# A change to a kernel

A Trainium2 kernel in raw Bass. Each change is traced through the code before it is run; then its result is given, and at the end why.

## The inputs

From the reference program:

~~~python
kernel_name = 'mk_vit_tower_d2_tok_img1024_r4_897436'
~~~

The reference program's inputs, by name, type and shape:

~~~text
x: float32 [32, 3, 96, 96]
L0_tok_W_lin: float32 [256, 768]
L0_tok_b_lin: float32 [256]
L0_tok_class_token: float32 [1, 1, 256]
L0_tok_position_embeddings: float32 [1, 37, 256]
L0_attn_cond_in_W: float32 [256, 128]
L0_attn_rot_theta: float32 [64]
L0_attn_cond_norm_w: float32 [128]
L0_attn_delta_W: float32 [128, 784]
L0_attn_qkv_ramp_logit: float32 [3, 256]
L0_attn_beta_ramp_logit: float32 [16]
L0_attn_ctrl_W: float32 [256, 1056]
L0_attn_ctrl_b: float32 [1056]
L0_attn_q_conv_w: float32 [256, 4]
L0_attn_k_conv_w: float32 [256, 4]
L0_attn_v_conv_w: float32 [256, 4]
L0_attn_out_norm_w: float32 [16]
L0_attn_out_proj_W: float32 [256, 256]
L0_attn_out_proj_b: float32 [256]
L0_ffn_w1: float32 [1024, 256]
L0_ffn_conv_w: float32 [1024, 1, 3]
L0_ffn_conv_b: float32 [1024]
L0_ffn_w2: float32 [256, 1024]
L1_attn_Wq: float32 [16, 16, 256]
L1_attn_bq: float32 [16, 16]
L1_attn_Wk: float32 [16, 16, 256]
L1_attn_bk: float32 [16, 16]
L1_attn_Wv: float32 [16, 16, 256]
L1_attn_bv: float32 [16, 16]
L1_ffn_gate_w: float32 [32, 256]
L1_ffn_gate_bias: float32 [32]
L1_ffn_w_gate: float32 [32, 128, 256]
L1_ffn_w_up: float32 [32, 128, 256]
L1_ffn_w_down: float32 [32, 256, 128]
L1_ffn_sh_gate: float32 [256, 256]
L1_ffn_sh_up: float32 [256, 256]
L1_ffn_sh_down: float32 [256, 256]
~~~

## The kernel

This version passes the check below. Parts that the changes do not touch are left out, as marked.

~~~python
from contextlib import ExitStack
import numpy as np
import concourse.bass as bass
from concourse import mybir
F32, F16, BF16 = mybir.dt.float32, mybir.dt.float16, mybir.dt.bfloat16
ALU = mybir.AluOpType
ACT = mybir.ActivationFunctionType
AX = mybir.AxisListType.X
B, S, D, H = 32, 37, 256, 16
DH = D // H
T = B * S
NP = S - 1
FK = 3 * 16 * 16 // 128
NCH = 4
BC = B // NCH
CH = BC * S
HG, HJ = 4, 4
BW = 128
HID = 1024
FC = HID // 128
NE, NX = 32, 34
NT = (T + 127) // 128
TP = NT * 128
LAST = T - (NT - 1) * 128
BP = B // 2
HALF = T // 2
HT = (HALF + 127) // 128
LEAD = 6
MAGIC = 12582912.0
NEG = -1.0e30
WS = 256.0
AS = 16.0
TWO_PI_HI, TWO_PI_LO = 6.28125, 0.0019353071795864769
SMALL = {}
# ... lines 35 to 39 left out
NSMALL = _at
EVENTS = (
# ... lines 42 to 47 left out
    + [f"ln{i}_{k}" for i in range(1, 5) for k in ("sq", "rec", "xh", "xl")]
    + ["states", "csq", "crec", "chh", "chl", "dbh", "dbl"]
    + ["conv", "post", "qksq", "qkrec", "kqh", "kql", "vh", "vl"]
    + ["decay", "km", "u", "later", "added", "prodq", "o", "qcol", "qadded", "ocopy", "oread",
       "osq", "oms", "ors", "on", "ogh", "ogl"]
    + ["wsum", "wq", "xabs", "am1", "mx1_tok", "xq", "fy", "fconv", "sil", "fabs", "am2", "mx2_tok", "scaled", "hq", "taps"]
    + ["pad1", "qk1h", "qk1l", "v1h", "km1", "psub", "pexp", "pth"]
    + ["combine", "shared_one", "whi", "wsc", "wlo", "gu", "silu", "t1", "a", "ah", "al", "dn", "res"]
)
def plan_tiles():
    place, count = {}, {"act": 0, "dve": 0, "oq": 0}
    def add(key, who):
        count[who] += 1
        place[key] = (len(place), who, count[who])
    def norm(name):
        for q in range(NCH):
            add((name, "m", q), "dve")
        add((name, "v"), "act")
        for q in range(NCH):
            add((name, "r", q), "dve")
# ... lines 68 to 96 left out
                add(("A", j, c, n), "act")
        for n in range(7):
            add(("AT", j, n), "dve")
    for g in range(1, len(GROUPS)):
        place[("W", g)] = (len(place), "sub", GROUPS[g][0])
    for g in QGROUPS:
        add(("oq", g), "oq")
    add(("ws",), "dve")
# ... lines 105 to 109 left out
    def token_max(name):
        for n in range(3):
            add((name, "t", n), "dve")
        for n in range(3):
            add((name, "r", n), "act")
        for n in range(3):
            add((name, "m", n), "act")
# ... lines 117 to 149 left out
        add(("hR", n), "act")
    return place
GROUPS = [(t, min(t + 8, S)) for t in range(0, S, 8)]
QGROUPS = [4]
OPARTS = [0, 32, S]
QROWS = GROUPS[QGROUPS[0]][0]
RING, QRING, QLAG = 6, 4, 3
FORDER = [("f1", 0)] + [x for f in range(1, FC, 2) for x in
                        [("f1", f)] + ([("f1", f + 1)] if f + 1 < FC else []) + [("fc", f)]]
SCALED = (2, 4, 6)
SSPLIT = [3, 3, 3, 3, 3, 1]
PROBE = {"s1": ("op", 1, NCH - 1), "s2": ("f2", 1, NCH - 1), "s3": ("OT", 7)}
ASPLIT = [6, 6, 5, 5, 5, 5]
ASTART = [sum(ASPLIT[:i]) for i in range(len(ASPLIT))]
def tower(nc, a, out, probe=None):
    place = plan_tiles()
    order = list(place)
    with ExitStack() as ctx:
        def sb(name, shape, dt=F32):
            return ctx.enter_context(nc.sbuf_tensor(name, shape, dt))
        def sem(name):
            return ctx.enter_context(nc.semaphore(name))
        ev = {name: sem(name) for name in EVENTS}
        own = {e: sem("own_" + e) for e in ("act", "dve", "pool")}
        filled = {"act": sem("filled_act"), "dve": sem("filled_dve")}
        emptied = {"act": sem("emptied_act"), "dve": sem("emptied_dve"), "sub": ev["u"], "oq": ev["oread"]}
        psum = ctx.enter_context(nc.psum_tensor("psum", [128, 8, 512], F32))
        banks = [psum[:, i] for i in range(8)]
        def bank(key):
            return banks[place[key][0] % 8]
        def who(key):
            return place[key][1]
        def nth(key):
            return place[key][2]
        def full(eng, key):
            eng.wait_ge(filled[who(key)], nth(key))
        hT = sb("hT", [128, 2, T])
        xh = sb("xh", [128, 2, TP], F16)
        xl = sb("xl", [128, 2, TP], F16)
        ident = sb("ident", [128, 128])
# ... lines 190 to 198 left out
        ARENA = 44800
        arena = sb("arena", [128, ARENA])
        def carve(at, *shape, dt=F32, parts=128):
            n = int(np.prod(shape))
            words = n if dt == F32 else (n + 1) // 2
            assert at + words <= ARENA, (at, words)
            v = arena[0:parts, at:at + words]
            if dt != F32:
                v = v.bitcast(dt)
            names = "abcde"[:len(shape)]
            return v.rearrange(f"p ({' '.join(names)}) -> p {' '.join(names)}",
                               **{k: s for k, s in zip(names[1:], shape[1:])}) if len(shape) > 1 else v
        def sm(name, i=0, rows=slice(0, 128)):
            return small[rows, SMALL[name][0] + i:SMALL[name][0] + i + 1]
        def after(eng, key):
            eng.wait_ge(emptied[who(key)], nth(key))
        def cols(q, n=CH):
            return slice(q * n, (q + 1) * n)
        def seq(v):
            return v.rearrange("p (b s) -> p b s", s=S)
# ... lines 219 to 224 left out
        LN_AT = 34100
# ... lines 226 to 265 left out
        vl = carve(39264, 2, T, dt=F16)
        gb = carve(40448, 2, HJ, S)
        AB = carve(19100, HJ, 2, S, S)
        bvt = carve(11840, S, HJ, DH)
        ASB = carve(0, 2, S, 128, parts=74)
        KM = carve(30052, 2, B, 2, S, dt=F16)
        KML = carve(9472, 2, B, 2, S, dt=F16)
        ring = carve(0, RING, 512)
        inner = carve(3072, 7 * HJ * DH)
        qring = carve(8064, QRING, 320)
        prodq = carve(3968, 2, HJ * DH * QROWS)
        o = carve(9472, S, HJ, DH)
        osq = carve(30052, S, HJ, DH)
        oms = carve(15008, 2, S * HJ)
        gate = carve(40744, 2, T)
# ... lines 281 to 283 left out
        w1raw = carve(33340, 2, HID)
        w2raw = carve(35388, FC, D)
# ... lines 286 to 295 left out
        wsum = carve(18948, 4)
        wabs = carve(30052, 2048)
# ... lines 298 to 311 left out
        P_ = carve(14528, 2, BP, HG, 64)
# ... lines 313 to 319 left out
        WH = carve(0, NX // 2, 2, 3, D, dt=F16)
        WL = carve(13056, NX // 2, 2, 3, D, dt=F16)
# ... lines 322 to 324 left out
        t1 = carve(30016, HALF)
# ... lines 326 to 328 left out
        LG = 34352
# ... lines 330 to 348 left out
        comb_dram = nc.dram_tensor("comb", [NX // 2, 2, 2, HALF], F32).ap()
        def added_by(s_, g):
            return sum(len(GROUPS) - 1 - x // 8 for x in range(s_)) + g - s_ // 8
        def q_columns(s_):
            return [g for g in QGROUPS if s_ < GROUPS[g][1]]
        def column(eng, dst, kind, s_, t0, t1):
            w = t1 - t0
            a_ = AB[:, :, kind, t0:t1, s_].rearrange("p j t -> p t j").unsqueeze(3).to_broadcast([128, w, HJ, DH])
            u = bvt[:, s_].unsqueeze(1).to_broadcast([128, w, HJ, DH])
            return eng.tensor_tensor(dst[:, 0:w * HJ * DH].rearrange("p (t j v) -> p t j v", j=HJ, v=DH), a_, u,
                                     ALU.mult)
        block = ctx.enter_context(nc.Block())
        GATE_UP, ACC = 3, 0
        out_rows = out.rearrange("b s d -> (b s) d")
        def half_tiles(hf):
            return [(i, hf * HALF + 128 * i, min(128, HALF - 128 * i)) for i in range(HT)]
        def moe_sp(sp):
            def weights(i, s_):
                sp.dma_start(wraw[:, s_], a["wmoe"][i, s_]).then_inc(ev[f"wraw{s_}"], 16)
            def combine(hf, i, s_):
                sp.dma_start(cb_[:, s_], comb_dram[i, s_, hf:hf + 1].partition_broadcast(128)).then_inc(
                    ev[f"comb{s_}"], 16)
# ... lines 371 to 379 left out
            for hf in range(2):
                base = NX * hf
                for s_ in range(2):
                    if hf:
                        sp.wait_ge(ev["t1"], base - 1 + s_)
                    combine(hf, 0, s_)
                if hf == 0:
                    with sp.Fori(0, (NX - LEAD - 2) // 2) as i:
                        for s_ in range(2):
                            sp.wait_ge(ev["t1"], i * 2 + (s_ + 1))
                            combine(hf, i + 1, s_)
                            sp.wait_ge(ev["wlo"], i * 2 + (s_ + LEAD + 1))
# ... lines 392 to 409 left out
            def low(i, s_):
                return pool.tensor_tensor(WL[:, i, s_], wraw[:, s_], WH[:, i, s_], ALU.subtract)
# ... lines 412 to 419 left out
            def high(i, s_, count):
                act.wait_ge(ev[f"wraw{s_}"], count)
                act.activation(WH[:, i, s_], wraw[:, s_], ACT.Copy, scale=WS).then_inc(ev["whi"], 1)
                act.activation(wraw[:, s_], wraw[:, s_], ACT.Copy, scale=WS).then_inc(ev["wsc"], 1)
# ... lines 424 to 445 left out
            def turn(e2, s_, first, loop):
                act.wait_ge(ev["gu"], e2 + (s_ + 1))
                if not first or s_:
                    act.wait_ge(ev["a"], e2 + s_)
                act.activation(sg.rearrange("p (c t) -> p c t", c=2), psum[:, GATE_UP:GATE_UP + 2, 0:CH], ACT.Silu,
                               scale=1.0 / WS).then_inc(ev["silu"], 1)
                if not first:
                    act.wait_ge(ev["dn"], e2 + (s_ - 1))
                act.wait_ge(ev["a"], e2 + (s_ + 1))
                act.activation(ah[:, s_], t1, ACT.Copy).then_inc(ev["ah"], 1)
# ... lines 456 to 578 left out
            def down(hf, i, s_, e2, start=False, stop=False):
                pe.wait_ge(ev["al"], e2 + (s_ + 1))
                for t, _, m in half_tiles(0):
                    dst = psum[0:m, ACC + t // 2, (t % 2) * D:(t % 2) * D + D]
                    lo, hi = al[:, s_, 128 * t:128 * t + m], ah[:, s_, 128 * t:128 * t + m]
                    pe.matmul(dst, hi, WH[:, i, s_, 2], start=start and t % 2 == 0, stop=False, skip_group_check=True)
                    pe.matmul(dst, hi, WL[:, i, s_, 2], start=False, stop=False, skip_group_check=True)
                    ins = pe.matmul(dst, lo, WH[:, i, s_, 2], start=False, stop=stop, skip_group_check=True)
                ins.then_inc(ev["dn"], 1)
# ... lines 588 to 602 left out
            def load(dst, src, name):
                sp.dma_start(dst, src).then_inc(ev[name], 16)
# ... lines 605 to 631 left out
        def _(pool):
            chain = [0]
            def link(ins, hold=True):
                chain[0] += 1
                ins.then_inc(own["pool"], 1)
                if hold:
                    pool.wait_ge(own["pool"], chain[0])
            link(pool.memset(ident[:], 1.0))
            link(pool.affine_select(out=ident[:], in_=ident[:], pattern=[[-1, 128]], compare_op=ALU.is_equal, fill=0.0,
                                 base=0, channel_multiplier=1))
            link(pool.tensor_copy(identh[:], ident[:]))
            link(pool.memset(mean_ones[:], 1.0 / D))
            link(pool.memset(spread[:], 1.0 / 32))
            link(pool.memset(hm[:], 1.0))
            link(pool.affine_select(out=hm[:], in_=hm[:], pattern=[[-16, 8]], compare_op=ALU.is_ge, fill=0.0, base=0,
# ... lines 647 to 682 left out
            for j in range(HJ):
                bt = gb[:, 1, j, :].unsqueeze(2).to_broadcast([128, S, S])
                pool.tensor_tensor(AB[:, j, 0], dq[:, j], bt, ALU.mult).then_inc(ev["decay"], 1)
                pool.wait_ge(ev["decay"], j + 1)
            after(pool, ("AT", HJ - 1, 6))
            m = 0
            for s_ in range(S):
                if s_:
                    pool.wait_ge(ev["u"], s_)
                if s_ < QROWS:
                    if s_ >= 2:
                        pool.wait_ge(ev["o"], s_ - 1)
                    w = s_ + 1
                    dst = prodq[:, s_ % 2, 0:HJ * DH * w].rearrange("p (s j v) -> p s j v", j=HJ, v=DH)
                    aq = AB[:, :, 1, s_, 0:w].rearrange("p j s -> p s j").unsqueeze(3).to_broadcast([128, w, HJ, DH])
                    pool.tensor_tensor(dst, aq, bvt[:, 0:w], ALU.mult).then_inc(
                        ev["prodq"], 1)
                for g in q_columns(s_):
                    if m >= QRING:
                        pool.wait_ge(ev["qadded"], m - QRING + 1)
                    column(pool, qring[:, m % QRING], 1, s_, max(s_, GROUPS[g][0]), GROUPS[g][1]).then_inc(
                        ev["qcol"], 1)
                    m += 1
            after(pool, ("op", 1, NCH - 1))
            for i in range(FC // 2):
                for k in range(3):
# ... lines 709 to 724 left out
        def _(act):
            chain = [0]
            def link(ins, hold=True):
                chain[0] += 1
                ins.then_inc(own["act"], 1)
                if hold:
                    act.wait_ge(own["act"], chain[0])
            def norm(name, split=True):
                for q in range(NCH):
                    after(act, (name, "m", q))
                    act.activation(sq[:, :, cols(q)], xc[:, :, cols(q)], ACT.Square).then_inc(ev[name + "_sq"], 1)
                full(act, (name, "v"))
                act.activation(sd, bank((name, "v"))[:, 0:CH], ACT.Sqrt, bias=eps[:, 0:1]).then_inc(emptied["act"], 1)
                for q in range(NCH):
                    after(act, (name, "r", q))
                    if split:
                        act.activation(xh[:, :, cols(q)], xc[:, :, cols(q)], ACT.Copy).then_inc(ev[name + "_xh"], 1)
            act.wait_ge(ev["l_wlin"], 16)
            act.activation(wlinh, wlin, ACT.Copy).then_inc(ev["wlinh"], 1)
            for q in range(NCH):
                act.wait_ge(ev[f"l_x{q}"], 16)
# ... lines 746 to 782 left out
            def through_silu(m):
                act.wait_ge(ev["conv"], m + 1)
                act.activation(post[:, m], acc[:, m % 2], ACT.Silu).then_inc(ev["post"], 1)
                act.wait_ge(ev["post"], m + 1)
                if m < 4:
                    act.activation(squares[:, m], post[:, m], ACT.Square).then_inc(ev["qksq"], 1)
                else:
                    act.activation(vh[:, m - 4], post[:, m], ACT.Copy).then_inc(ev["vh"], 1)
            act.wait_ge(ev["ln1_xl"], NCH)
            for m in range(6):
# ... lines 793 to 809 left out
            for m in range(4):
                after(act, ("n2r", m, NCH - 1))
                act.activation(kqh[:, m % 2, :, 1 - m // 2, :], seq(post[:, m]), ACT.Copy).then_inc(ev["kqh"], 1)
            for j in range(HJ):
                if j == 0:
# ... lines 815 to 818 left out
                for c in range(2):
                    for n in range(len(ASPLIT)):
                        full(act, ("A", j, c, n))
                        b0, nb = ASTART[n], ASPLIT[n]
                        src = bank(("A", j, c, n))[0:74, 0:nb * 74].rearrange("p (b g s) -> p g b s", b=nb, g=2)
                        dst = ASB[:, j % 2].rearrange("p s (g b) -> p g b s", g=HG)[:, 2 * c:2 * c + 2, b0:b0 + nb, :]
                        act.activation(dst, src, ACT.Copy).then_inc(emptied["act"], 1)
            for i, w in ((0, w1raw), (1, w2raw)):
                act.wait_ge(ev["l_w1"], 32)
                act.activation(wabs, w.rearrange("p a b -> p (a b)"), ACT.Abs,
                                        accum_out=wsum[:, i:i + 1]).then_inc(ev["wsum"], 1)
                act.wait_ge(ev["wsum"], i + 1)
            act.wait_ge(ev["o"], QROWS)
            act.activation(osq[:, 0:QROWS], o[:, 0:QROWS], ACT.Square).then_inc(ev["osq"], 1)
            for i, g in enumerate(QGROUPS):
                t0, t1 = GROUPS[g]
                act.wait_ge(ev["qadded"], sum(len(q_columns(x)) for x in range(t1)) - (len(q_columns(t1 - 1)) - 1))
                src = bank(("oq", g))[:, 0:64 * (t1 - t0)].rearrange("p (t j v) -> p t j v", j=HJ, v=DH)
                act.activation(o[:, t0:t1], src, ACT.Copy).then_inc(ev["ocopy"], 1)
                act.activation(osq[:, t0:t1], src, ACT.Square).then_inc(ev["oread"], 1)
            for i in range(2):
                act.wait_ge(ev["oms"], i + 1)
                act.activation(oms[:, 1, OPARTS[i] * HJ:OPARTS[i + 1] * HJ], oms[:, 0, OPARTS[i] * HJ:OPARTS[i + 1] * HJ],
                               ACT.Sqrt, scale=1.0 / DH, bias=eps[:, 1:2]).then_inc(ev["ors"], 1)
            after(act, ("oT", 9))
            for q in range(NCH):
                act.activation(ogh[:, :, cols(q)], og[:, :, cols(q)], ACT.Copy).then_inc(ev["ogh"], 1)
            def token_max(name):
                for kind, dst in (("r", rcb), ("m", mxb)):
                    for n in range(3):
                        w = min(512, T - 512 * n)
                        full(act, (name, kind, n))
                        act.activation(dst[:, 512 * n:512 * n + w], bank((name, kind, n))[:, 0:w], ACT.Copy).then_inc(emptied["act"], 1)
            norm("ln2", split=False)
            act.activation(sq, xc, ACT.Abs).then_inc(ev["xabs"], 1)
            token_max("mx1")
            for f in range(0, FC, 2):
# ... lines 856 to 907 left out
        def _(dve):
            chain = [0]
            def link(ins, hold=True):
                chain[0] += 1
                ins.then_inc(own["dve"], 1)
                if hold:
                    dve.wait_ge(own["dve"], chain[0])
# ... lines 915 to 936 left out
            def low_images(q):
                dve.wait_ge(ev["xth"], q + 1)
                dve.tensor_tensor(xtl[:, :, cols(q, n)], xraw[:, :, cols(q, n)], xth[:, :, cols(q, n)],
                                           ALU.subtract).then_inc(ev["xtl"], 1)
                dve.wait_ge(ev["xtl"], q + 1)
# ... lines 942 to 958 left out
            def tok_evac(q):
                for c in range(2):
                    full(dve, ("tok", c, q))
                    pc = small[:, pos0 + c * S + 1:pos0 + (c + 1) * S]
                    dve.tensor_tensor(seq(hT[:, c])[:, q * BC:(q + 1) * BC, 1:S],
                                              bank(("tok", c, q))[:, 0:n].rearrange("p (b s) -> p b s", s=NP),
                                              pc.unsqueeze(1).to_broadcast([128, BC, NP]), ALU.add).then_inc(emptied["dve"], 1)
                    after(dve, ("tok", c, q))
# ... lines 967 to 988 left out
            def by_pos(x):
                return x.unsqueeze(1).to_broadcast([128, B, S])
# ... lines 991 to 1035 left out
            def low_qk(m):
                dve.wait_ge(ev["kqh"], m + 1)
                kq = 1 - m // 2
                dve.tensor_tensor(kql[:, m % 2, :, kq, :], seq(post[:, m]), kqh[:, m % 2, :, kq, :],
                                           ALU.subtract).then_inc(ev["kql"], 1)
# ... lines 1041 to 1051 left out
            for n_ in range(5):
# ... lines 1053 to 1055 left out
                dve.tensor_tensor(bvt[:, t0:t0 + nt], bank(("vT", n_))[:, 0:nt * 64].rearrange(
                    "p (t j v) -> p t j v", j=HJ, v=DH), beta, ALU.mult).then_inc(emptied["dve"], 1)
                after(dve, ("vT", n_))
            def mask_keys(j):
                if j:
                    full(dve, ("A", j - 1, 1, len(ASPLIT) - 1))
                for c in range(2):
                    for g_ in range(2):
# ... lines 1064 to 1066 left out
                        if c and g_:
                            ins.then_inc(ev["km"], 1)
                            dve.wait_ge(ev["km"], j + 1)
                        else:
                            link(ins, hold=False)
            dve.wait_ge(ev["vl"], 2)
            mask_keys(0)
            for j in range(HJ):
                if j + 1 < HJ:
                    mask_keys(j + 1)
                for n_ in range(7):
                    s0, ns = 6 * n_, min(6, S - 6 * n_)
                    full(dve, ("AT", j, n_))
                    dve.wait_ge(ev["decay"], j + 1)
                    dst = AB[:, j, :, :, s0:s0 + ns].rearrange("p i t s -> p s i t")
                    dve.tensor_tensor(dst, bank(("AT", j, n_))[:, 0:ns * 74].rearrange(
# ... lines 1083 to 1085 left out
            def reduce_o(t):
                dve.wait_ge(ev["prodq"], t + 1)
                w = t + 1
                dve.tensor_reduce(o[:, t], prodq[:, t % 2, 0:HJ * DH * w].rearrange(
                    "p (s j v) -> p j v s", j=HJ, v=DH), AX, ALU.add).then_inc(ev["o"], 1)
            n_ = 0
            for g, (g0, g1) in enumerate(GROUPS):
                if g:
                    dve.wait_ge(ev["added"], added_by(g0 - 1, g))
                    rows = bvt[:, g0:g1].rearrange("p t j v -> p (t j v)")
                    dve.tensor_tensor(rows, rows, bank(("W", g))[:, 0:64 * (g1 - g0)], ALU.subtract).then_inc(ev["u"], 1)
                for s_ in range(g0, g1):
                    if s_:
                        dve.wait_ge(ev["u"], s_)
                    inside = s_ + 1 < g1
                    if inside:
                        link(column(dve, inner, 0, s_, s_ + 1, g1), hold=False)
                        inner_done = chain[0]
                    for g2 in range(g + 1, len(GROUPS)):
                        if n_ >= RING:
                            dve.wait_ge(ev["added"], n_ - RING + 1)
                        column(dve, ring[:, n_ % RING], 0, s_, *GROUPS[g2]).then_inc(ev["later"], 1)
                        n_ += 1
                        if inside and g2 == g + 1:
                            break
                    if inside:
                        dve.wait_ge(own["dve"], inner_done)
                        rows = bvt[:, s_ + 1:g1].rearrange("p t j v -> p (t j v)")
                        dve.tensor_tensor(rows, rows, inner[:, 0:64 * (g1 - s_ - 1)], ALU.subtract).then_inc(ev["u"], 1)
                        for g2 in range(g + 2, len(GROUPS)):
                            if n_ >= RING:
                                dve.wait_ge(ev["added"], n_ - RING + 1)
                            column(dve, ring[:, n_ % RING], 0, s_, *GROUPS[g2]).then_inc(ev["later"], 1)
                            n_ += 1
                    if 1 <= s_ <= QROWS:
                        reduce_o(s_ - 1)
            def quantise():
                full(dve, ("ws",))
                dve.tensor_scalar(wsum[:, 2:4], bank(("ws",))[:, 0:2], 1.0 / HID, 1e-5, ALU.mult, ALU.max).then_inc(emptied["dve"], 1)
                after(dve, ("ws",))
                link(dve.reciprocal(wsum[:, 0:2], wsum[:, 2:4]))
                for i, (w, wq) in enumerate(((w1raw, w1q), (w2raw, w2q))):
                    flat = w.rearrange("p a b -> p (a b)")
                    link(dve.tensor_scalar(flat, flat, wsum[:, i:i + 1], MAGIC, ALU.mult, ALU.add))
                    link(dve.tensor_scalar(flat, flat, -MAGIC, 1.0, ALU.add, ALU.min))
                    dve.tensor_scalar(wq.rearrange("p a b -> p (a b)"), flat, -1.0, None, ALU.max).then_inc(ev["wq"], 1)
                    dve.wait_ge(ev["wq"], i + 1)
            for i in range(2):
                ts = slice(OPARTS[i], OPARTS[i + 1])
                tj = slice(OPARTS[i] * HJ, OPARTS[i + 1] * HJ)
                dve.wait_ge(ev["osq"], 1)
                if i:
                    dve.wait_ge(ev["oread"], len(QGROUPS))
                dve.tensor_reduce(oms[:, 0, tj].rearrange("p (t j) -> p t j", j=HJ), osq[:, ts], AX, ALU.add).then_inc(
                    ev["oms"], 1)
            for i in range(2):
# ... lines 1142 to 1145 left out
                if i:
                    dve.wait_ge(ev["ocopy"], len(QGROUPS))
                dve.tensor_tensor(o[:, ts], o[:, ts], oms[:, 0, tj].rearrange("p (t j) -> p t j", j=HJ).unsqueeze(
                    3).to_broadcast([128, OPARTS[i + 1] - OPARTS[i], HJ, DH]), ALU.mult).then_inc(ev["on"], 1)
                dve.wait_ge(ev["on"], i + 1)
            quantise()
            for n_ in range(10):
# ... lines 1153 to 1201 left out
            def largest(f):
                dve.wait_ge(ev["fabs"], f + 1)
                dve.tensor_tensor(am, fab[:, 0] if f == 0 else am, fab[:, f % 2], ALU.max).then_inc(ev["am2"], 1)
                dve.wait_ge(ev["am2"], f + 1)
# ... lines 1206 to 1262 left out
            def mask1(j):
                if j:
                    dve.wait_ge(filled["dve"], nth(("S", j - 1, len(SSPLIT) - 1)))
                for c in range(2):
                    for g_ in range(2):
                        one = hm[:, 4 * g_ + j:4 * g_ + j + 1]
                        link(dve.tensor_scalar(km1[:, c, :, g_, :], seq(k1h[:, c]), one, None, ALU.mult), hold=False)
                        dve.tensor_scalar(km1l[:, c, :, g_, :], seq(k1l[:, c]), one, None, ALU.mult).then_inc(ev["km1"], 1)
# ... lines 1271 to 1275 left out
                    dve.tensor_tensor(x, bank(("S", j, n))[0:101, 0:148 * k].rearrange("p (x s) -> p x s", s=S),
                                              causal[0:101].unsqueeze(1).to_broadcast([101, 4 * k, S]), ALU.add).then_inc(emptied["dve"], 1)
# ... lines 1278 to 1325 left out
        def _(pe):
            def fill(key):
                n = place[key][0]
                if n >= 8:
                    after(pe, order[n - 8])
                return banks[n % 8]
            def product(dst, wh, wl, mh, ml, start, stop):
                pe.matmul(dst, wh, mh, start=start, stop=False)
                pe.matmul(dst, wh, ml, start=False, stop=False)
                return pe.matmul(dst, wl, mh, start=False, stop=stop)
# ... lines 1336 to 1395 left out
            def control(ps, w, wd, q):
                for k in range(2):
                    product(ps, ctrlh[:, k, w], ctrll[:, k, w], xh[:, k, cols(q)], xl[:, k, cols(q)], k == 0, False)
                return product(ps, dwh[:, wd], dwl[:, wd], chh[:, cols(q)], chl[:, cols(q)], False, True)
# ... lines 1400 to 1430 left out
            for n_ in range(5):
                ps = fill(("vT", n_))
                for t in range(8 * n_, min(8 * n_ + 8, S)):
                    for hg in range(HG):
# ... lines 1435 to 1437 left out
                        ins = pe.matmul(dst, seq(vl[:, hg // 2])[:, :, t], pick, start=False, stop=True)
                ins.then_inc(filled[who(("vT", n_))], 1)
            for j in range(HJ):
                pe.wait_ge(ev["km"], j + 1)
                for c in range(2):
                    for n_, nb in enumerate(ASPLIT):
# ... lines 1444 to 1455 left out
                        ins = pe.transpose(ps[:, 74 * (s_ % 6):74 * (s_ % 6) + 74], ASB[:, j % 2, s_, :],
                                           ident[0:74, 0:74])
                    ins.then_inc(filled[who(("AT", j, n_))], 1)
            n_, m = 0, 0
            for s_ in range(S + QLAG):
                if s_ < S:
                    for g in range(s_ // 8 + 1, len(GROUPS)):
                        bk = fill(("W", g)) if s_ == 0 else bank(("W", g))
                        w = 64 * (GROUPS[g][1] - GROUPS[g][0])
                        pe.wait_ge(ev["later"], n_ + 1)
                        pe.matmul(bk[:, 0:w], ident[:], ring[:, n_ % RING, 0:w], start=s_ == 0,
                                  stop=s_ + 1 == GROUPS[g][0], skip_group_check=True).then_inc(ev["added"], 1)
                        n_ += 1
                x = s_ - QLAG
                for g in q_columns(x) if x >= 0 else []:
                    bk = fill(("oq", g)) if x == 0 else bank(("oq", g))
                    t0, (g0, g1) = max(x, GROUPS[g][0]), GROUPS[g]
                    pe.wait_ge(ev["qcol"], m + 1)
                    pe.matmul(bk[:, 64 * (t0 - g0):64 * (g1 - g0)], ident[:], qring[:, m % QRING, 0:64 * (g1 - t0)],
                              start=x == 0, stop=x + 1 == g1, skip_group_check=True).then_inc(ev["qadded"], 1)
                    m += 1
            pe.wait_ge(ev["wsum"], 2)
            pe.matmul(fill(("ws",))[:, 0:2], mean_ones[:], wsum[:, 0:2], start=True, stop=True).then_inc(filled[who(("ws",))], 1)
            for n_ in range(10):
                if n_ in (0, 8):
                    pe.wait_ge(ev["on"], 1 + n_ // 8)
                ps = fill(("oT", n_))
                for t in range(4 * n_, min(4 * n_ + 4, S)):
                    ins = pe.transpose(ps[0:64, 128 * (t % 4):128 * (t % 4) + 128],
# ... lines 1485 to 1496 left out
            def token_max(name):
# ... lines 1498 to 1504 left out
                for kind, row in (("r", 1), ("m", 3)):
                    for n in range(3):
                        bk = fill((name, kind, n))
                        for i in range(4 * n, min(4 * n + 4, NT)):
                            w = min(128, T - 128 * i)
                            ins = pe.matmul(bk[:, 128 * (i % 4):128 * (i % 4) + w],
                                            mxt[0:w, row, i:i + 1].to_broadcast([w, 128]), ident[0:w, 0:w],
                                            start=True, stop=True)
                        ins.then_inc(filled[who((name, kind, n))], 1)
            norm("ln2", lambda q: ("op", 1, q))
            pe.wait_ge(ev["am1"], 1)
# ... lines 1516 to 1629 left out
def lay_out(i):
# ... lines 1631 to 1656 left out
    def put(name, v):
        s[:v.shape[0], SMALL[name][0]:SMALL[name][1]] = v
# ... lines 1659 to 1676 left out
    put("onw", np.tile(f["L0_attn_out_norm_w"], 128 // DH).reshape(128, 1))
    a["small"] = s
    return a
def kernel(**inputs):
    import concourse.bacc as _bacc
    from concourse.bass_utils import run_bass_kernel_spmd as _run
    nc = _bacc.Bacc("TRN2", target_bir_lowering=False, num_devices=1)
    arrays = {"in_" + n: v for n, v in lay_out(inputs).items()}
    a = {n[3:]: nc.dram_tensor(n, v.shape, mybir.dt.from_np(v.dtype), kind="ExternalInput").ap()
         for n, v in arrays.items()}
    out = nc.dram_tensor("out", (B, S, D), F32, kind="ExternalOutput").ap()
    tower(nc, a, out)
    r = _run(nc, [arrays], core_ids=[0])
    return r.results[0]["out"]
~~~

## The check

Each version is built for the chip and then run in the instruction-level simulator with its race detector on. The run must end, and the outputs must be finite and agree with the reference within bounds. A version can fail by a data race, a semaphore race, a deadlock, NaN or inf, wrong values, a read of memory that it has not written, or a refusal by the build. The simulator fills memory that was never written with NaN and refuses most reads of bytes that still belong to an earlier tile.

## Change 1, to the kernel above

~~~diff
--- before.py
+++ after.py
@@ -48,7 +48,7 @@
     + [f"ln{i}_{k}" for i in range(1, 5) for k in ("sq", "rec", "xh", "xl")]
     + ["states", "csq", "crec", "chh", "chl", "dbh", "dbl"]
     + ["conv", "post", "qksq", "qkrec", "kqh", "kql", "vh", "vl"]
-    + ["decay", "km", "u", "later", "added", "prodq", "o", "qcol", "qadded", "ocopy", "oread",
+    + ["decay", "km", "rload", "u", "bcopy", "ucopy", "later", "added", "prodq", "o", "qcol", "qadded", "ocopy", "oread",
        "osq", "oms", "ors", "on", "ogh", "ogl"]
     + ["wsum", "wq", "xabs", "am1", "mx1_tok", "xq", "fy", "fconv", "sil", "fabs", "am2", "mx2_tok", "scaled", "hq", "taps"]
     + ["pad1", "qk1h", "qk1l", "v1h", "km1", "psub", "pexp", "pth"]
@@ -97,8 +97,8 @@
                 add(("A", j, c, n), "act")
         for n in range(7):
             add(("AT", j, n), "dve")
-    for g in range(1, len(GROUPS)):
-        place[("W", g)] = (len(place), "sub", GROUPS[g][0])
+    for g in range(len(GROUPS)):
+        place[("R", g)] = (len(place), "row", GROUPS[g][1])
     for g in QGROUPS:
         add(("oq", g), "oq")
     add(("ws",), "dve")
@@ -150,10 +150,23 @@
         add(("hR", n), "act")
     return place
 GROUPS = [(t, min(t + 8, S)) for t in range(0, S, 8)]
-QGROUPS = [4]
-OPARTS = [0, 32, S]
+QGROUPS = [3, 4]
 QROWS = GROUPS[QGROUPS[0]][0]
-RING, QRING, QLAG = 6, 4, 3
+OPARTS = [0, QROWS, S]
+QWIDE = 64 * (S - QROWS)
+RING, QRING = 3, 3
+def q_until(s_):
+    if s_ >= 24:
+        return min(s_ + 1, 18 + ((s_ - 23) * 19 + 12) // 13)
+    return max(0, 9 * (s_ - 3) // 10)
+def later_ops(s_):
+    g = s_ // 8 + 1
+    n = len(GROUPS)
+    if g == n:
+        return []
+    return [(g, g + 1), (g + 1, n)] if s_ + 1 == GROUPS[g][0] and g + 1 < n else [(g, n)]
+def finals(s_):
+    return s_ - s_ // 8
 FORDER = [("f1", 0)] + [x for f in range(1, FC, 2) for x in
                         [("f1", f)] + ([("f1", f + 1)] if f + 1 < FC else []) + [("fc", f)]]
 SCALED = (2, 4, 6)
@@ -172,7 +185,7 @@
         ev = {name: sem(name) for name in EVENTS}
         own = {e: sem("own_" + e) for e in ("act", "dve", "pool")}
         filled = {"act": sem("filled_act"), "dve": sem("filled_dve")}
-        emptied = {"act": sem("emptied_act"), "dve": sem("emptied_dve"), "sub": ev["u"], "oq": ev["oread"]}
+        emptied = {"act": sem("emptied_act"), "dve": sem("emptied_dve"), "row": ev["ucopy"], "oq": ev["oread"]}
         psum = ctx.enter_context(nc.psum_tensor("psum", [128, 8, 512], F32))
         banks = [psum[:, i] for i in range(8)]
         def bank(key):
@@ -266,15 +279,17 @@
         vl = carve(39264, 2, T, dt=F16)
         gb = carve(40448, 2, HJ, S)
         AB = carve(19100, HJ, 2, S, S)
-        bvt = carve(11840, S, HJ, DH)
+        bvt = carve(12032, S, HJ, DH)
         ASB = carve(0, 2, S, 128, parts=74)
         KM = carve(30052, 2, B, 2, S, dt=F16)
         KML = carve(9472, 2, B, 2, S, dt=F16)
-        ring = carve(0, RING, 512)
-        inner = carve(3072, 7 * HJ * DH)
-        qring = carve(8064, QRING, 320)
-        prodq = carve(3968, 2, HJ * DH * QROWS)
-        o = carve(9472, S, HJ, DH)
+        ring = carve(0, RING, 64 * (S - 8))
+        prodq = carve(5568, 2, HJ * DH * QROWS)
+        qring = carve(37436, QRING, QWIDE)
+        inner = carve(40260, 7 * HJ * DH)
+        o = carve(9664, S, HJ, DH)
+        ut = carve(15400, HJ, DH, S)
+        negident = carve(44300, 128)
         osq = carve(30052, S, HJ, DH)
         oms = carve(15008, 2, S * HJ)
         gate = carve(40744, 2, T)
@@ -349,12 +364,21 @@
         comb_dram = nc.dram_tensor("comb", [NX // 2, 2, 2, HALF], F32).ap()
         def added_by(s_, g):
             return sum(len(GROUPS) - 1 - x // 8 for x in range(s_)) + g - s_ // 8
-        def q_columns(s_):
-            return [g for g in QGROUPS if s_ < GROUPS[g][1]]
-        def column(eng, dst, kind, s_, t0, t1):
+        def row(s_, n=1):
+            g = s_ // 8
+            return bank(("R", g))[:, 64 * (s_ - 8 * g):64 * (s_ - 8 * g + n)]
+        def row_ready(eng, s_):
+            g = s_ // 8
+            if s_ > 8 * g:
+                eng.wait_ge(ev["u"], finals(s_))
+            elif g:
+                eng.wait_ge(ev["added"], added_by(s_ - 1, g))
+            else:
+                eng.wait_ge(ev["rload"], 1)
+        def column(eng, dst, kind, s_, t0, t1, u):
             w = t1 - t0
             a_ = AB[:, :, kind, t0:t1, s_].rearrange("p j t -> p t j").unsqueeze(3).to_broadcast([128, w, HJ, DH])
-            u = bvt[:, s_].unsqueeze(1).to_broadcast([128, w, HJ, DH])
+            u = u.unsqueeze(1).to_broadcast([128, w, HJ, DH])
             return eng.tensor_tensor(dst[:, 0:w * HJ * DH].rearrange("p (t j v) -> p t j v", j=HJ, v=DH), a_, u,
                                      ALU.mult)
         block = ctx.enter_context(nc.Block())
@@ -640,6 +664,7 @@
             link(pool.affine_select(out=ident[:], in_=ident[:], pattern=[[-1, 128]], compare_op=ALU.is_equal, fill=0.0,
                                  base=0, channel_multiplier=1))
             link(pool.tensor_copy(identh[:], ident[:]))
+            link(pool.tensor_scalar(negident, ident[:], -1.0, None, ALU.mult))
             link(pool.memset(mean_ones[:], 1.0 / D))
             link(pool.memset(spread[:], 1.0 / 32))
             link(pool.memset(hm[:], 1.0))
@@ -685,24 +710,19 @@
                 pool.tensor_tensor(AB[:, j, 0], dq[:, j], bt, ALU.mult).then_inc(ev["decay"], 1)
                 pool.wait_ge(ev["decay"], j + 1)
             after(pool, ("AT", HJ - 1, 6))
-            m = 0
             for s_ in range(S):
-                if s_:
-                    pool.wait_ge(ev["u"], s_)
+                pool.wait_ge(ev["ucopy"], s_ + 1)
                 if s_ < QROWS:
                     if s_ >= 2:
                         pool.wait_ge(ev["o"], s_ - 1)
                     w = s_ + 1
-                    dst = prodq[:, s_ % 2, 0:HJ * DH * w].rearrange("p (s j v) -> p s j v", j=HJ, v=DH)
-                    aq = AB[:, :, 1, s_, 0:w].rearrange("p j s -> p s j").unsqueeze(3).to_broadcast([128, w, HJ, DH])
-                    pool.tensor_tensor(dst, aq, bvt[:, 0:w], ALU.mult).then_inc(
-                        ev["prodq"], 1)
-                for g in q_columns(s_):
-                    if m >= QRING:
-                        pool.wait_ge(ev["qadded"], m - QRING + 1)
-                    column(pool, qring[:, m % QRING], 1, s_, max(s_, GROUPS[g][0]), GROUPS[g][1]).then_inc(
-                        ev["qcol"], 1)
-                    m += 1
+                    dst = prodq[:, s_ % 2, 0:HJ * DH * w].rearrange("p (j v s) -> p j v s", j=HJ, v=DH)
+                    aq = AB[:, :, 1, s_, 0:w].unsqueeze(2).to_broadcast([128, HJ, DH, w])
+                    pool.tensor_tensor(dst, aq, ut[:, :, :, 0:w], ALU.mult).then_inc(ev["prodq"], 1)
+                for x in range(q_until(s_ - 1), q_until(s_)):
+                    if x >= QRING:
+                        pool.wait_ge(ev["qadded"], x - QRING + 1)
+                    column(pool, qring[:, x % QRING], 1, x, max(x, QROWS), S, bvt[:, x]).then_inc(ev["qcol"], 1)
             after(pool, ("op", 1, NCH - 1))
             for i in range(FC // 2):
                 for k in range(3):
@@ -823,16 +843,26 @@
                         src = bank(("A", j, c, n))[0:74, 0:nb * 74].rearrange("p (b g s) -> p g b s", b=nb, g=2)
                         dst = ASB[:, j % 2].rearrange("p s (g b) -> p g b s", g=HG)[:, 2 * c:2 * c + 2, b0:b0 + nb, :]
                         act.activation(dst, src, ACT.Copy).then_inc(emptied["act"], 1)
-            for i, w in ((0, w1raw), (1, w2raw)):
-                act.wait_ge(ev["l_w1"], 32)
-                act.activation(wabs, w.rearrange("p a b -> p (a b)"), ACT.Abs,
-                                        accum_out=wsum[:, i:i + 1]).then_inc(ev["wsum"], 1)
-                act.wait_ge(ev["wsum"], i + 1)
-            act.wait_ge(ev["o"], QROWS)
-            act.activation(osq[:, 0:QROWS], o[:, 0:QROWS], ACT.Square).then_inc(ev["osq"], 1)
+            def weight_sums():
+                for i, w in ((0, w1raw), (1, w2raw)):
+                    act.wait_ge(ev["l_w1"], 32)
+                    act.activation(wabs, w.rearrange("p a b -> p (a b)"), ACT.Abs,
+                                   accum_out=wsum[:, i:i + 1]).then_inc(ev["wsum"], 1)
+                    act.wait_ge(ev["wsum"], i + 1)
+            act.wait_ge(ev["rload"], len(GROUPS))
+            for s_ in range(S):
+                row_ready(act, s_)
+                src = row(s_).rearrange("p (j v) -> p j v", j=HJ)
+                act.activation(bvt[:, s_], src, ACT.Copy).then_inc(ev["bcopy"], 1)
+                act.activation(ut[:, :, :, s_], src, ACT.Copy).then_inc(ev["ucopy"], 1)
+                if s_ == 12:
+                    weight_sums()
+                if s_ == QROWS + 4:
+                    act.wait_ge(ev["o"], QROWS)
+                    act.activation(osq[:, 0:QROWS], o[:, 0:QROWS], ACT.Square).then_inc(ev["osq"], 1)
             for i, g in enumerate(QGROUPS):
                 t0, t1 = GROUPS[g]
-                act.wait_ge(ev["qadded"], sum(len(q_columns(x)) for x in range(t1)) - (len(q_columns(t1 - 1)) - 1))
+                act.wait_ge(ev["qadded"], t1)
                 src = bank(("oq", g))[:, 0:64 * (t1 - t0)].rearrange("p (t j v) -> p t j v", j=HJ, v=DH)
                 act.activation(o[:, t0:t1], src, ACT.Copy).then_inc(ev["ocopy"], 1)
                 act.activation(osq[:, t0:t1], src, ACT.Square).then_inc(ev["oread"], 1)
@@ -1086,39 +1116,30 @@
             def reduce_o(t):
                 dve.wait_ge(ev["prodq"], t + 1)
                 w = t + 1
-                dve.tensor_reduce(o[:, t], prodq[:, t % 2, 0:HJ * DH * w].rearrange(
-                    "p (s j v) -> p j v s", j=HJ, v=DH), AX, ALU.add).then_inc(ev["o"], 1)
+                dve.tensor_reduce(o[:, t], prodq[:, t % 2, 0:HJ * DH * w].rearrange("p (j v s) -> p j v s", j=HJ, v=DH),
+                                  AX, ALU.add).then_inc(ev["o"], 1)
+            added_after = [added_by(s_, hi - 1) for s_ in range(S) for _, hi in later_ops(s_)]
             n_ = 0
-            for g, (g0, g1) in enumerate(GROUPS):
-                if g:
-                    dve.wait_ge(ev["added"], added_by(g0 - 1, g))
-                    rows = bvt[:, g0:g1].rearrange("p t j v -> p (t j v)")
-                    dve.tensor_tensor(rows, rows, bank(("W", g))[:, 0:64 * (g1 - g0)], ALU.subtract).then_inc(ev["u"], 1)
-                for s_ in range(g0, g1):
-                    if s_:
-                        dve.wait_ge(ev["u"], s_)
-                    inside = s_ + 1 < g1
-                    if inside:
-                        link(column(dve, inner, 0, s_, s_ + 1, g1), hold=False)
-                        inner_done = chain[0]
-                    for g2 in range(g + 1, len(GROUPS)):
-                        if n_ >= RING:
-                            dve.wait_ge(ev["added"], n_ - RING + 1)
-                        column(dve, ring[:, n_ % RING], 0, s_, *GROUPS[g2]).then_inc(ev["later"], 1)
-                        n_ += 1
-                        if inside and g2 == g + 1:
-                            break
-                    if inside:
-                        dve.wait_ge(own["dve"], inner_done)
-                        rows = bvt[:, s_ + 1:g1].rearrange("p t j v -> p (t j v)")
-                        dve.tensor_tensor(rows, rows, inner[:, 0:64 * (g1 - s_ - 1)], ALU.subtract).then_inc(ev["u"], 1)
-                        for g2 in range(g + 2, len(GROUPS)):
-                            if n_ >= RING:
-                                dve.wait_ge(ev["added"], n_ - RING + 1)
-                            column(dve, ring[:, n_ % RING], 0, s_, *GROUPS[g2]).then_inc(ev["later"], 1)
-                            n_ += 1
-                    if 1 <= s_ <= QROWS:
-                        reduce_o(s_ - 1)
+            for s_ in range(S):
+                g1 = GROUPS[s_ // 8][1]
+                u = row(s_).rearrange("p (j v) -> p j v", j=HJ)
+                inside = s_ + 1 < g1
+                row_ready(dve, s_)
+                if inside:
+                    link(column(dve, inner, 0, s_, s_ + 1, g1, u), hold=False)
+                    inner_done = chain[0]
+                    if 2 <= s_ < QROWS + 2:
+                        reduce_o(s_ - 2)
+                    dve.wait_ge(own["dve"], inner_done)
+                    rest = row(s_ + 1, g1 - s_ - 1)
+                    dve.tensor_tensor(rest, rest, inner[:, 0:64 * (g1 - s_ - 1)], ALU.subtract).then_inc(ev["u"], 1)
+                for lo, hi in later_ops(s_):
+                    if n_ >= RING:
+                        dve.wait_ge(ev["added"], added_after[n_ - RING])
+                    column(dve, ring[:, n_ % RING], 0, s_, GROUPS[lo][0], GROUPS[hi - 1][1], u).then_inc(ev["later"], 1)
+                    n_ += 1
+                if not inside and 2 <= s_ < QROWS + 2:
+                    reduce_o(s_ - 2)
             def quantise():
                 full(dve, ("ws",))
                 dve.tensor_scalar(wsum[:, 2:4], bank(("ws",))[:, 0:2], 1.0 / HID, 1e-5, ALU.mult, ALU.max).then_inc(emptied["dve"], 1)
@@ -1456,29 +1477,37 @@
                         ins = pe.transpose(ps[:, 74 * (s_ % 6):74 * (s_ % 6) + 74], ASB[:, j % 2, s_, :],
                                            ident[0:74, 0:74])
                     ins.then_inc(filled[who(("AT", j, n_))], 1)
-            n_, m = 0, 0
-            for s_ in range(S + QLAG):
-                if s_ < S:
-                    for g in range(s_ // 8 + 1, len(GROUPS)):
-                        bk = fill(("W", g)) if s_ == 0 else bank(("W", g))
-                        w = 64 * (GROUPS[g][1] - GROUPS[g][0])
-                        pe.wait_ge(ev["later"], n_ + 1)
-                        pe.matmul(bk[:, 0:w], ident[:], ring[:, n_ % RING, 0:w], start=s_ == 0,
-                                  stop=s_ + 1 == GROUPS[g][0], skip_group_check=True).then_inc(ev["added"], 1)
-                        n_ += 1
-                x = s_ - QLAG
-                for g in q_columns(x) if x >= 0 else []:
-                    bk = fill(("oq", g)) if x == 0 else bank(("oq", g))
-                    t0, (g0, g1) = max(x, GROUPS[g][0]), GROUPS[g]
-                    pe.wait_ge(ev["qcol"], m + 1)
-                    pe.matmul(bk[:, 64 * (t0 - g0):64 * (g1 - g0)], ident[:], qring[:, m % QRING, 0:64 * (g1 - t0)],
-                              start=x == 0, stop=x + 1 == g1, skip_group_check=True).then_inc(ev["qadded"], 1)
-                    m += 1
+            after(pe, ("vT", 4))
+            for g, (g0, g1) in enumerate(GROUPS):
+                w = 64 * (g1 - g0)
+                pe.matmul(fill(("R", g))[:, 0:w], ident[:], bvt[:, g0:g1].rearrange("p t j v -> p (t j v)"), start=True,
+                          stop=g == 0, skip_group_check=True).then_inc(ev["rload"], 1)
+            oq = [fill(("oq", g)) for g in QGROUPS]
+            n_ = 0
+            for s_ in range(S + 2):
+                for lo, hi in later_ops(s_) if s_ < S else []:
+                    pe.wait_ge(ev["later"], n_ + 1)
+                    for g in range(lo, hi):
+                        (g0, g1), base = GROUPS[g], GROUPS[lo][0]
+                        pe.matmul(row(g0, g1 - g0), negident, ring[:, n_ % RING, 64 * (g0 - base):64 * (g1 - base)],
+                                  start=False, stop=s_ + 1 == g0, skip_group_check=True).then_inc(ev["added"], 1)
+                    n_ += 1
+                for x in range(q_until(s_ - 3), q_until(s_ - 2)) if s_ >= 2 else []:
+                    at = max(x, QROWS)
+                    pe.wait_ge(ev["qcol"], x + 1)
+                    for bk, g in zip(oq, QGROUPS):
+                        g0, g1 = GROUPS[g]
+                        t0 = max(x, g0)
+                        if x < g1:
+                            ins = pe.matmul(bk[:, 64 * (t0 - g0):64 * (g1 - g0)], ident[:],
+                                            qring[:, x % QRING, 64 * (t0 - at):64 * (g1 - at)],
+                                            start=x == 0, stop=x + 1 == g1, skip_group_check=True)
+                    ins.then_inc(ev["qadded"], 1)
             pe.wait_ge(ev["wsum"], 2)
             pe.matmul(fill(("ws",))[:, 0:2], mean_ones[:], wsum[:, 0:2], start=True, stop=True).then_inc(filled[who(("ws",))], 1)
             for n_ in range(10):
-                if n_ in (0, 8):
-                    pe.wait_ge(ev["on"], 1 + n_ // 8)
+                if n_ in (0, QROWS // 4):
+                    pe.wait_ge(ev["on"], 1 + n_ // (QROWS // 4))
                 ps = fill(("oT", n_))
                 for t in range(4 * n_, min(4 * n_ + 4, S)):
                     ins = pe.transpose(ps[0:64, 128 * (t % 4):128 * (t % 4) + 128],
~~~

### Trace

1. The diff, hunk by hunk.
- EVENTS gains `rload`, `bcopy`, `ucopy`.
- `plan_tiles`: four `W` tiles become five `R` tiles (who `row`). `oq` has two tiles, since `QGROUPS = [3, 4]`.
- Constants: QROWS=24, QWIDE=64*13=832, RING=3, QRING=3. `q_until`, `later_ops` and `finals` are new.
- `emptied["row"]` is `ucopy`.
- Carves: `bvt`, `prodq`, `qring`, `inner` and `o` move, `ring` changes size; `ut` and `negident` are new.
- Helpers `row` and `row_ready`; `column` takes `u`.
- Pool: writes `negident`, waits on `ucopy`, writes `prodq` in (j v s) order and `qring` by `q_until`.
- ACT: copies each row to `bvt` and `ut`; weight sums move to s_=12 and the first `osq` to s_=28.
- DVE: the recurrence runs in PSUM rows.
- PE: loads R tiles from `bvt`, accumulates through `negident`, and feeds two oq banks. The oT waits follow QROWS.

2. Space, in 4-byte words.
- ring 0 to 5568 (3*1856); prodq to 5568+3072=8640; o 9664 to 12032; bvt 12032 to 14400; oms 15008 to 15304; ut 15400 to 17768.
- wsum is at 18948; AB runs from 19100 to 30052.
- w2raw ends at 37436, where qring starts; qring ends at 39932. inner runs 40260 to 40708, negident 44300 to 44428, below 44800.
- The printed buffers live during the recurrence are disjoint. Carves left out between them cannot be checked.

3. Do the moved buffers overwrite live data?
- ring and prodq lie on ASB (0 to 9472). DVE waits `rload` >= 1, which PE gives after its last ASB transpose, and matmuls complete in program order. Pool waits for `("AT", 3, 6)`.
- o lies on KML (9472 to 11840). `reduce_o(0)` runs at s_=2, after all A products.
- inner covers the tail of vl and part of gb. gb is read by the Pool `decay` multiplies and DVE waited `decay` >= 4; vl was read for vT.
- qring's printed overlap is with vl, dead by then.
- `negident` is written by Pool with `link`. PE first reads it after `later` >= 1, from DVE, which waited for the later Pool `decay` work. Closed for the printed carves.

4. PSUM tiles.
- Seven AT(3) tiles precede R0, so R0 follows `("A",3,1,5)`, R1 to R4 follow AT 0 to 3, the oq tiles follow AT 4 and 5, and ws follows AT 6.
- R0 to R4, two oq and ws make eight tiles, so none of these shares a bank.
- oT 0 reuses R0 and waits `ucopy` >= 8. Does that cover DVE's reads? DVE's last read of R0 is the ring column at s_=7, and PE waited for its `later`. For R4, the s_=35 subtraction precedes ACT's row 36 through `u`. Closed.

5. Row readiness.
- s_=1: finals=1, one subtraction. s_=9: 9-1=8, seven in group 0 plus s_=8. s_=33: 33-4=29, 28 plus one. s_=36: 32, the total.
- At s_=8, `added_by(7,1)` = 7*4+1 = 29. `later_ops(7)` is [(1,2),(2,5)], so increment 29 is group 1's last matmul.
- At s_=32 the wait is `added_by(31,4)` = 80, the last one.
- Each R group opens with `start=True` over its whole used width, and later matmuls have `start=False`. The Trainium skill's PSUM page says such writes accumulate where the bit is set and that VectorE writes do not change bits. DVE writes an R bank only after PE has finished it, so signs and sums are right: b minus the contributions.

6. Ring reuse. DVE's n-th operation waits `added_after[n-3]`, the cumulative count through group hi-1. For op (1,5) at s_=0 it is 4; for (1,2) at s_=7 it is 29; for (2,5) it is 32. The matmul slice is offset from `GROUPS[lo][0]`, as the column was laid out. The widest column is 29 rows, 1856 words, exactly one slot.

7. Query columns.
- `q_until`: 0 through s_=4, 18 at 23, 20 at 24, 21 at 25, 23 at 26, 36 at 35, 37 at 36. No x exceeds s_.
- PE at step s_ takes q_until(s_-3) to q_until(s_-2); the last step, 38, reaches 37. One `qadded` is given per x, so ACT's waits of 32 and 37 match.
- At x=0 both oq banks are started over all columns. At x=32 to 36 only group 4 is written. The slot offset is 64*(t0-at): for x=10, g=4 it is 512 to 832, right.
- `column` reads `bvt[:, x]` after a wait on `ucopy` only. `bcopy` was issued just before on ACT, whose queue is strict FIFO. The same-engine completion order is also what PE relies on with `km`.

8. Can the engines wait in a circle?
- Pool at step s needs x-3 consumed. Two steps of `q_until` add at most 3, so PE step s suffices. PE step s waits for DVE's `later` of step s, which may wait `reduce_o(s-2)`, whose `prodq` Pool issued two steps earlier.
- DVE's ring wait points to PE step 22 at the tightest, s_=24, and PE's earlier query work needs Pool step 19 at most.
- Pool's `o` >= s_-1 needs `reduce_o(s_-2)`, in DVE step s_. ACT at s_=28 waits `o` >= 24, reached in DVE step 25.
- No cycle in printed lines. The `l_w1` load's waits are left out.

9. SBUF data hazards.
- ACT overwrites `bvt` only after `rload` >= 5, when PE has read all groups.
- ACT writes `ut[..., s_]` while Pool may read columns 0 to an earlier w. The elements are interleaved at stride 37 but disjoint.
- `prodq` slot s_%2 is rewritten after `reduce_o(s_-2)`.
- `inner` at s_=1 is rewritten after `u` >= 1; at s_=8 the preceding subtraction was waited for at s_=7.
- wabs and osq share 30052; `wsum` >= 2 separates them.

10. Operand rules. The DVE column has AB in SBUF and `u` in PSUM; the subtraction has one PSUM input and an fp32 PSUM output. Pool touches SBUF only: `ut`, `bvt`, AB, `prodq`, `qring`. These are legal.

11. Same-bank access. ACT's `activation(bvt[:, s_], src, ...)` and DVE's `column(..., u)` both read row s_ with no order between them. DVE's subtraction may write rows s_+1 onward of that bank while ACT still reads row s_. The bytes are disjoint, so there is no byte race. The Trainium skill's PSUM page warns that two engines in one bank and quadrant collide on silicon, reads against reads included. PE is never in that bank then: it writes later R banks or oq banks. This suspicion stays open, since it depends on whether the detector counts ACT against DVE at bank grain.

12. Tail. OPARTS is [0, 24, 37]. oT waits `on` >= 1 at n_=0 and >= 2 at n_=6, where t=24 begins. `osq` reads o rows 0 to 23 after `o` >= 24. Consistent. Hidden waits on `u` or on Pool's chain count cannot be seen.

13. Weighing. Counts, slots, bits and operands all close. The riskiest new access is ACT's unordered read of an R bank beside DVE; at byte level it closes through `eng.wait_ge(ev["u"], finals(s_))`, because later DVE writes touch only higher rows. The bank-level question is the remaining doubt and would show as a data race. The forecast is a pass, with that reservation.

Verdict before the run: it passes the check (chance of passing: 66 in 100).

### Result

The version failed with a data race.

~~~text
PsumBankConflict: PSUM bank conflict (core 0): Activation READ(psum) and the earlier DVE READ(psum) both use PSUM bank 5, partitions 0-31, and nothing orders them: the earlier instruction is DVE instruction #181 and engine Activation is only synchronized with DVE instructions through #174.
Prior Instruction I-1906 : DVE TensorTensor wait:S[u]>=1 out=[dt.float32@arena_set+40260:[[44800, 128], [1, 384]]] in=[dt.float32@arena_set+19175:[[44800, 128], [37, 6], [2738, 4], [0, 16]], dt.float32@psum_set+2624:[[4096, 128], [0, 6], [1, 64]]] op=AluOpType.mult  update:S[own_dve]++1
Current Instruction I-883 : ACT Activation wait:S[rload]>=1 out=[dt.float32@arena_set+12032:[[44800, 128], [1, 64]]] in=[dt.float32@psum_set+2560:[[4096, 128], [1, 64]], 0, 1, 0] func=ActivationFunctionType.Copy  update:S[bcopy]++1
~~~

## Trying a fix

Step 11 left this open. `I-883` is ACT's row 0 `bcopy` at `psum_set+2560`; `I-1906` is DVE's step 1 inner column at 2624, both in bank 5. A repair must order both ACT row reads before each subtraction and keep DVE's inner and ring columns out of the bank.

~~~diff
--- before.py
+++ after.py
@@ -1123,7 +1123,8 @@
             for s_ in range(S):
                 g1 = GROUPS[s_ // 8][1]
-                u = row(s_).rearrange("p (j v) -> p j v", j=HJ)
+                u = bvt[:, s_]
                 inside = s_ + 1 < g1
                 row_ready(dve, s_)
+                dve.wait_ge(ev["bcopy"], s_ + 1)
                 if inside:
                     link(column(dve, inner, 0, s_, s_ + 1, g1, u), hold=False)
@@ -1132,4 +1133,5 @@
                         reduce_o(s_ - 2)
                     dve.wait_ge(own["dve"], inner_done)
+                    dve.wait_ge(ev["ucopy"], s_ + 1)
                     rest = row(s_ + 1, g1 - s_ - 1)
                     dve.tensor_tensor(rest, rest, inner[:, 0:64 * (g1 - s_ - 1)], ALU.subtract).then_inc(ev["u"], 1)
~~~

DVE now touches an R bank only in the subtraction, after `ucopy` >= s_+1, and ACT's next row waits for that subtraction through `u`. Both columns read `bvt[:, s_]` after `bcopy`. No space changes. The new chain makes DVE wait for ACT, whose s_=12 weight sums wait on the left-out `l_w1` load; ACT's `o` >= 24 wait at s_=28 is met in DVE step 25. A hidden overlap of the moved carves is the main remaining risk. Chance of passing: 80 in 100.

The patched version passed the check.

The pass confirms the order: DVE's only R-bank access is the subtraction, after `ucopy` >= s_+1. The patched version was not run on a chip. The patch cures the fault; it gives up the columns' direct PSUM read and DVE's start before ACT's `bvt` copy. "A repair must order" and "keep DVE's inner and ring columns out of the bank" are too strong: the accesses need an order, but ACT's reads need not come before the subtraction, and the column reads could stay in PSUM if they too were ordered against ACT's. "ACT's next row waits for that subtraction through `u`" holds within a group; a group's first row waits on `added`, or on `rload` at row 0.

## Why change 1 failed

The deciding rule is in the message and in the Trainium skill's PSUM page: two engines in one bank and quadrant must be ordered, reads against reads included. Before the change, the printed lines have only DVE reading the `W` banks, after its wait on PE's `added`, so no second reader needed ordering. On a chip, the page measured overlapping ACT and DVE reads ending in error 1004, mostly with wrong data.

The trace in hindsight. Step 11 found the pair and the rule, then wrote "This suspicion stays open, since it depends on whether the detector counts ACT against DVE at bank grain." The check's wording says only "a data race" and does not settle the grain, but the cited page names ACT with DVE and read with read. The unordered pair therefore breaks a rule of the chip and should have weighed against a pass. 

Step 13 repeated the error: "at byte level it closes" tests bytes where the unit is bank by quadrant, so its pass does not follow.

Step 7 rested Pool's `bvt` read after `ucopy` on ACT's queue order and on another engine's reliance on `km`. The passing run shows no fault there. The patched version still has Pool wait on `ucopy` alone, while DVE's reads of `bvt` wait on `bcopy` itself.

To carry over. When two different engines among TensorE, ScalarE and VectorE access the same PSUM bank and quadrant, require that semaphore waits order every pair of their accesses, directly or through a chain, even for two reads of disjoint columns.
